# A change to a kernel

A Trainium2 kernel in raw Bass. Each change is traced through the code before it is run; then its result is given, and at the end why.

## The inputs

From the reference program:

~~~python
kernel_name = 'mk_rec_standalone_d1_rec_r8_7b5d07'
_drawn_inputs = setup_inputs
def setup_inputs(seed: int=0):
    np.random.seed(seed)
    _w = jnp.asarray
    def _rec_inputs():
        import jax
        import jax.numpy as jnp
        _rk = jax.random.key(seed)
        r_padded_embeddings = -0.000161372 + 0.999968 * jax.random.normal(jax.random.fold_in(_rk, 1), (512, 200, 128), jnp.float32)
        r_lengths = jax.random.randint(jax.random.fold_in(_rk, 2), (512,), 1, 200, jnp.int32)
        return (r_padded_embeddings, r_lengths)
    r_padded_embeddings, r_lengths = _rec_inputs()
    def _L0_rec_setup():
        import jax, jax.numpy as jnp
        import numpy as np
        LN_EPS = 1e-05
        key = jax.random.key(seed)
        k1, k2, k3 = jax.random.split(key, 3)
        B, L, D = (512, 200, 128)
        padded_embeddings = jax.random.normal(k1, (B, L, D), dtype=jnp.float32)
        lengths = jnp.maximum(jax.random.randint(k2, (B,), 0, L), 1).astype(jnp.int64)
        w_att = jax.random.normal(k3, (D,), dtype=jnp.float32) * (1.0 / np.sqrt(D))
        b_att = jnp.zeros((1,), dtype=jnp.float32)
        ln_gamma = jnp.ones((D,), dtype=jnp.float32)
        ln_beta = jnp.zeros((D,), dtype=jnp.float32)
        return {'padded_embeddings': padded_embeddings, 'lengths': lengths, 'w_att': w_att, 'b_att': b_att, 'ln_gamma': ln_gamma, 'ln_beta': ln_beta}
    _L0_rec_all = _L0_rec_setup()
    _L0_rec_in = {k: v for k, v in _L0_rec_all.items() if k in ('w_att', 'b_att', 'ln_gamma', 'ln_beta')}
    del _L0_rec_all
    return {'r_padded_embeddings': r_padded_embeddings, 'r_lengths': r_lengths, 'L0_rec_w_att': _L0_rec_in['w_att'], 'L0_rec_b_att': _L0_rec_in['b_att'], 'L0_rec_ln_gamma': _L0_rec_in['ln_gamma'], 'L0_rec_ln_beta': _L0_rec_in['ln_beta']}
def setup_inputs(seed=0):
    import zlib
    import numpy as np
    out = dict(_drawn_inputs(seed))
    spreads = {'L0_rec_ln_gamma': (1.0, 0.2), 'L0_rec_ln_beta': (0.0, 0.1)}
    factors = {}
    for name, (base, spread) in spreads.items():
        noise = np.random.default_rng([zlib.crc32(name.encode()), seed]).standard_normal(out[name].shape)
        drawn = base * np.exp(spread * noise) if base else spread * noise
        out[name] = jnp.asarray(drawn.astype(out[name].dtype))
    for name, factor in factors.items():
        out[name] = (out[name] * factor).astype(out[name].dtype)
    return out
~~~

## The kernel

This version passes the check below.

~~~python
from contextlib import ExitStack
import concourse.bass as bass
from concourse import mybir
ALU = mybir.AluOpType
ACT = mybir.ActivationFunctionType
AX_X = mybir.AxisListType.X
F32 = mybir.dt.float32
I32 = mybir.dt.int32
P = 128
LN_EPS = 1e-5
MASKED = -3.0e38
def attention_pool_layernorm(nc, x, lengths, w_att, b_att, ln_gamma, ln_beta, out):
    B, L, D = x.shape
    SEGS = 8
    ROWS = L // SEGS
    TB = P // SEGS
    TILES = B // TB
    PB = 2 * TB
    GROUPS = P // PB
    SLOTS = 2 * GROUPS
    ROUNDS = TILES // SLOTS
    BUFS = 4
    QUAD = 32
    LAST, LAST_ROUND = TILES - 1, ROUNDS - 1
    LAST_PAIR = TILES // 2 - 1
    FIRST_LOADS = ((0, 8), (8, 17), (17, ROWS))
    LOADS = ((0, ROWS),)
    LATE_LOADS = ((0, 12), (12, ROWS))
    LAST_LOADS = ((0, 9), (9, 17), (17, 22), (22, ROWS))
    POOL_PARTS = ((3, 8), (8, 12))
    LAST_POOL_PARTS = ((3, 9),)
    POOL_FIRST, POOL_ROWS = 3, 9
    END_SPREADS = ((0, 5), (5, 14), (14, ROWS))
    HEAD = 6
    def tile(g, i):
        return SLOTS * g + i
    def pair_of(g, i):
        return GROUPS * g + i // 2
    def since(g, i, n):
        return not isinstance(g, int) or tile(g, i) >= n
    def is_first(g, i):
        return isinstance(g, int) and tile(g, i) == 0
    def is_last(g, i):
        return isinstance(g, int) and tile(g, i) == LAST
    def is_late(g, i):
        return isinstance(g, int) and tile(g, i) == LAST - 1
    def loads_of(g, i):
        return (FIRST_LOADS if is_first(g, i) else LAST_LOADS if is_last(g, i) else
                LATE_LOADS if is_late(g, i) else LOADS)
    def pool_parts_of(g, i):
        return LAST_POOL_PARTS if is_last(g, i) else POOL_PARTS
    def dve_rows_of(g, i):
        parts = pool_parts_of(g, i)
        return [j for j in range(ROWS) if not parts[0][0] <= j < parts[-1][1]]
    def load_with(g, i, j):
        return [k for k, (lo, hi) in enumerate(loads_of(g, i)) if lo <= j < hi][0]
    def each_tile(eng, step):
        for t in range(HEAD):
            step(0, t)
        with eng.Fori(0, LAST_ROUND) as g:
            for i in range(HEAD, HEAD + SLOTS):
                step(g, i)
        for i in range(HEAD, SLOTS):
            step(LAST_ROUND, i)
    assert L % SEGS == 0 and D == P and PB == 32 and TILES % SLOTS == 0 and SLOTS % BUFS == 0
    x_tiles = x.rearrange("(t b) (s j) d -> t (b s) (j d)", b=TB, s=SEGS)
    out_rounds = out.rearrange("(g p) d -> p g d", p=P)
    len_tiles = lengths.rearrange("(t b) -> t b", b=TB)
    with ExitStack() as ctx:
        def sb(name, shape, dt=F32):
            return ctx.enter_context(nc.sbuf_tensor(name, shape, dt))
        def psum(name, shape):
            return ctx.enter_context(nc.psum_tensor(name, shape, F32))
        def sem(name):
            return ctx.enter_context(nc.semaphore(name))
        xs = [sb(f"x_slot{s}", [P, ROWS, D]) for s in range(SLOTS)]
        ones = sb("ones", [1, P])
        rows_in = sb("rows_in", [1, 3 * D + 1])
        w_rep = sb("w_rep", [P, D])
        rest_rep = sb("rest_rep", [P, 2 * D + 1])
        gamma_rep, beta_rep, b_rep = rest_rep[:, 0:D], rest_rep[:, D:2 * D], rest_rep[:, 2 * D:2 * D + 1]
        ident = sb("ident", [P, P])
        sel = sb("sel", [P, 3 * TB])
        fold = sb("fold", [P, PB])
        len_i = sb("len_i", [TILES, TB], I32)
        len_f = sb("len_f", [TILES, TB])
        len_off = sb("len_off", [TILES, TB])
        len_end = sb("len_end", [TILES, TB])
        len_exp = sb("len_exp", [TILES, TB, SEGS])
        pos = sb("pos", [P, ROWS])
        is_pad = sb("is_pad", [P, TILES, ROWS])
        dve_prods = sb("dve_prods", [P, 2, len(dve_rows_of(LAST_ROUND, SLOTS - 1)), D])
        pool_prods = sb("pool_prods", [P, 2, POOL_ROWS, D])
        scores = sb("scores", [P, BUFS, ROWS])
        masked = sb("masked", [P, BUFS, ROWS])
        seg_max = sb("seg_max", [P, 2, QUAD])
        turned = sb("turned", [P, 2, QUAD])
        neg_batch_max = sb("neg_batch_max", [P, 2, QUAD // SEGS])
        neg_max = sb("neg_max", [P, 2, QUAD])
        probs = sb("probs", [P, BUFS, ROWS])
        seg_sum = sb("seg_sum", [P, BUFS])
        weights = sb("weights", [P, BUFS, ROWS, PB])
        partial = sb("partial", [P, 2, D])
        raw = sb("raw", [P, ROUNDS, D])
        stats = sb("stats", [P, 6])
        mean_var = sb("mean_var", [P, 2])
        var = sb("var", [P, ROUNDS])
        eps_z2 = sb("eps_z2", [P, ROUNDS])
        std = sb("std", [P, ROUNDS])
        rstd = sb("rstd", [P, ROUNDS])
        scaled = sb("scaled", [P, ROUNDS, D])
        result = sb("result", [P, ROUNDS, D])
        vec_ps = psum("vec_ps", [P, 512])
        w_ps, gamma_ps = vec_ps[:, 0:D], vec_ps[:, D:2 * D]
        penalty = psum("penalty", [P, 2 * 512])[:, :].rearrange("p (t j) -> p t j", t=TILES)[:, :, 0:ROWS]
        partial_ps = [psum(f"partial_ps{k}", [P, 512]) for k in range(2)]
        raw_ps = psum("raw_ps", [P, 512])
        z_ps = psum("z_ps", [P, 512])
        len_ps = raw_ps[:, 0:TILES]
        w_landed = sem("w_landed")
        len_landed = sem("len_landed")
        rest_landed = sem("rest_landed")
        ones_made = sem("ones_made")
        select_step = sem("select_step")
        consts_made = sem("consts_made")
        zeros_written = sem("zeros_written")
        setup_step = sem("setup_step")
        len_exp_ready = sem("len_exp_ready")
        len_p_ready = sem("len_p_ready")
        w_ps_ready = sem("w_ps_ready")
        w_rep_ready = sem("w_rep_ready")
        rest_ps_ready = sem("rest_ps_ready")
        rest_rep_ready = sem("rest_rep_ready")
        x_landed = [sem(f"x_landed{s}") for s in range(SLOTS)]
        x_first_landed = [sem(f"x_first_landed{k}") for k in range(1, len(FIRST_LOADS))]
        x_late_landed = [sem(f"x_late_landed{k}") for k in range(1, len(LATE_LOADS))]
        x_end_landed = [sem(f"x_end_landed{k}") for k in range(1, len(LAST_LOADS))]
        is_pad_ready = sem("is_pad_ready")
        penalty_ready = sem("penalty_ready")
        gamma_ps_ready = sem("gamma_ps_ready")
        dve_scores = sem("dve_scores")
        prods_ready = sem("prods_ready")
        act_scores = sem("act_scores")
        masked_ready = sem("masked_ready")
        seg_max_ready = sem("seg_max_ready")
        turned_ready = sem("turned_ready")
        batch_max_ready = sem("batch_max_ready")
        neg_max_ready = sem("neg_max_ready")
        probs_ready = sem("probs_ready")
        weights_ready = sem("weights_ready")
        end_weights_ready = sem("end_weights_ready")
        tiles_summed = sem("tiles_summed")
        partial_copied = sem("partial_copied")
        raw_summed = sem("raw_summed")
        z_summed = sem("z_summed")
        raw_copied = sem("raw_copied")
        stats_ready = sem("stats_ready")
        mean_var_ready = sem("mean_var_ready")
        eps_z2_ready = sem("eps_z2_ready")
        std_ready = sem("std_ready")
        rstd_ready = sem("rstd_ready")
        var_ready = sem("var_ready")
        scaled_ready = sem("scaled_ready")
        result_ready = sem("result_ready")
        out_written = sem("out_written")
        def row_vector(v):
            return v.rearrange("(o d) -> o d", o=1)
        def landed_of(g, i, k):
            if k == 0:
                return x_landed[i % SLOTS]
            return (x_first_landed if is_first(g, i) else x_late_landed if is_late(g, i) else x_end_landed)[k - 1]
        def wait_landed(eng, g, i, k):
            eng.wait_ge(landed_of(g, i, k), 16 * (g + i // SLOTS + 1) if k == 0 else 16)
        def of_round(buf, g):
            return buf[:, bass.ds(g, 1), :].rearrange("p o d -> p (o d)")
        block = ctx.enter_context(nc.Block())
        @block.sync
        def _(sp):
            def load(g, i):
                s = i % SLOTS
                for k, (lo, hi) in enumerate(loads_of(g, i)):
                    sp.dma_start(xs[s][:, lo:hi, :].rearrange("p j d -> p (j d)"),
                                 x_tiles[tile(g, i), :, lo * D:hi * D]).then_inc(landed_of(g, i, k), 16)
            for i in range(SLOTS):
                load(0, i)
            with sp.Fori(1, LAST_ROUND) as g:
                for i in range(SLOTS):
                    sp.wait_ge(tiles_summed, tile(g, i) - SLOTS + 1)
                    load(g, i)
            for i in range(SLOTS):
                sp.wait_ge(tiles_summed, tile(LAST_ROUND, i) - SLOTS + 1)
                load(LAST_ROUND, i)
            sp.wait_ge(result_ready, LAST_ROUND)
            sp.dma_start(out_rounds[:, 0:LAST_ROUND, :], result[:, 0:LAST_ROUND, :]).then_inc(out_written, 16)
            sp.wait_ge(result_ready, ROUNDS)
            sp.dma_start(out_rounds[:, LAST_ROUND, :], result[:, LAST_ROUND, :]).then_inc(out_written, 16)
            sp.wait_ge(out_written, 2 * 16)
        @block.gpsimd
        def _(pool):
            pool.memset(ident[:, :], 1.0).then_inc(select_step, 1)
            pool.memset(sel[:, :], 1.0).then_inc(select_step, 1)
            pool.wait_ge(select_step, 2)
            pool.affine_select(out=ident[:, :], in_=ident[:, :], compare_op=ALU.is_equal, fill=0.0, base=0,
                               pattern=[[-1, P]], channel_multiplier=1).then_inc(consts_made, 1)
            pool.affine_select(out=sel[:, :], in_=sel[:, :], compare_op=ALU.is_ge, fill=0.0, base=SEGS * TB,
                               pattern=[[-SEGS, 3 * TB]], channel_multiplier=1).then_inc(select_step, 1)
            pool.wait_ge(select_step, 3)
            pool.affine_select(out=sel[:, :], in_=sel[:, :], compare_op=ALU.is_ge, fill=0.0,
                               base=SEGS - 1 - SEGS * TB,
                               pattern=[[SEGS, 3 * TB]], channel_multiplier=-1).then_inc(consts_made, 1)
            pool.iota(pos[:, :], pattern=[[1, ROWS]], base=0, channel_multiplier=ROWS,
                      allow_small_or_imprecise_dtypes=True).then_inc(consts_made, 1)
            pool.iota(len_off[:, :], pattern=[[L, TB]], base=0, channel_multiplier=0,
                      allow_small_or_imprecise_dtypes=True).then_inc(consts_made, 1)
            pool.memset(seg_max[:, :, :], 0.0).then_inc(zeros_written, 1)
            for b in range(BUFS):
                other = (1 - b % 2) * TB
                pool.memset(weights[:, b, :, other:other + TB], 0.0).then_inc(zeros_written, 1)
            pool.wait_ge(consts_made, 4)
            pool.wait_ge(zeros_written, 1 + BUFS)
            pool.wait_ge(w_rep_ready, 1)
            def multiply(g, i):
                if since(g, i, 2):
                    pool.wait_ge(act_scores, tile(g, i) - 1)
                waited = -1
                for lo, hi in pool_parts_of(g, i):
                    k = load_with(g, i, hi - 1)
                    if k > waited:
                        wait_landed(pool, g, i, k)
                        waited = k
                    pool.tensor_tensor(pool_prods[:, i % 2, lo - POOL_FIRST:hi - POOL_FIRST, :],
                                       xs[i % SLOTS][:, lo:hi, :],
                                       w_rep[:, :].unsqueeze(1).to_broadcast([P, hi - lo, D]),
                                       ALU.mult).then_inc(prods_ready, 1)
            def spread(g, i):
                b, half = i % BUFS, i % 2
                pool.wait_ge(probs_ready, tile(g, i) + 1)
                if since(g, i, BUFS):
                    pool.wait_ge(tiles_summed, tile(g, i) - BUFS + 1)
                pool.tensor_tensor(
                    weights[:, b, :, half * TB:(half + 1) * TB],
                    probs[:, b, :].unsqueeze(2).to_broadcast([P, ROWS, TB]),
                    sel[:, TB:2 * TB].unsqueeze(1).to_broadcast([P, ROWS, TB]),
                    ALU.mult).then_inc(weights_ready, 1)
            def step(g, i):
                multiply(g, i)
                if since(g, i, 3) and not is_last(g, i):
                    spread(g, i - 3)
                if is_late(g, i) or is_last(g, i):
                    spread(g, i - 2)
            each_tile(pool, step)
            spread(LAST_ROUND, SLOTS - 2)
        @block.scalar
        def _(act):
            act.dma_start(rows_in[:, 0:D], row_vector(w_att)).then_inc(w_landed, 16)
            act.dma_start(len_i[:, :], len_tiles).then_inc(len_landed, 16)
            act.dma_start(rows_in[:, D:2 * D], row_vector(ln_gamma)).then_inc(rest_landed, 16)
            act.dma_start(rows_in[:, 2 * D:3 * D], row_vector(ln_beta)).then_inc(rest_landed, 16)
            act.dma_start(rows_in[:, 3 * D:3 * D + 1], row_vector(b_att)).then_inc(rest_landed, 16)
            act.wait_ge(w_ps_ready, 1)
            act.copy(w_rep[:, :], z_ps[:, 0:D]).then_inc(w_rep_ready, 1)
            def sum_row(g, i, j):
                prods = pool_prods[:, i % 2, j - POOL_FIRST, :]
                done = act.activation(prods, prods, ACT.Copy, accum_out=scores[:, i % BUFS, j:j + 1])
                if j == pool_parts_of(g, i)[-1][1] - 1:
                    done.then_inc(act_scores, 1)
            def exponentials(g, i, chain):
                b = i % BUFS
                if since(g, i, BUFS):
                    act.wait_ge(z_summed, pair_of(g, i) - 1)
                act.wait_ge(neg_max_ready, chain + 1)
                act.activation(probs[:, b, :], masked[:, b, :], ACT.Exp, bias=neg_max[:, i // 2 % 2, i % 2:i % 2 + 1],
                               accum_out=seg_sum[:, b:b + 1]).then_inc(probs_ready, 1)
            def add_penalty():
                act.wait_ge(rest_rep_ready, 1)
                act.wait_ge(is_pad_ready, 1)
                act.activation(penalty, is_pad[:, :, :], ACT.Identity, bias=b_rep, scale=MASKED).then_inc(penalty_ready, 1)
            def copy_raw(g):
                act.wait_ge(stats_ready, g + 1)
                act.copy(of_round(raw, g), raw_ps[:, 0:D]).then_inc(raw_copied, 1)
            def copy_partial(g, i):
                half = i // 2 % 2
                act.wait_ge(tiles_summed, tile(g, i) + 2)
                act.copy(partial[:, half, :], partial_ps[half][:, 0:D]).then_inc(partial_copied, 1)
            def square_z(g):
                act.wait_ge(z_summed, GROUPS * (g + 1))
                act.activation(eps_z2[:, bass.ds(g, 1)], z_ps[:, 0:1], ACT.Square,
                               scale=LN_EPS ** 0.5).then_inc(eps_z2_ready, 1)
            def step(g, i):
                if since(g, i, BUFS):
                    act.wait_ge(masked_ready, pair_of(g, i) - 1)
                for n, (lo, hi) in enumerate(pool_parts_of(g, i)):
                    act.wait_ge(prods_ready, 2 * tile(g, i) + n + 1)
                    for j in range(lo, hi):
                        sum_row(g, i, j)
                    if n == 0 and is_first(g, i):
                        act.wait_ge(rest_ps_ready, 1)
                        act.copy(rest_rep[:, :], z_ps[:, D:3 * D + 1]).then_inc(rest_rep_ready, 1)
                    if n == 0 and is_last(g, i):
                        exponentials(g, i - 1, LAST_PAIR)
                    elif n == 0 and since(g, i, 2) and i % 2 == 0:
                        exponentials(g, i - 2, pair_of(g, i) - 1)
                        exponentials(g, i - 1, pair_of(g, i) - 1)
                    elif n == 0 and since(g, i, 5) and i % 2 == 1:
                        copy_partial(g, i - 5)
                if is_first(g, i):
                    add_penalty()
                if since(g, i, SLOTS) and i % SLOTS == 3:
                    square_z(g + i // SLOTS - 1)
                if since(g, i, SLOTS) and i % SLOTS == 4:
                    copy_raw(g + i // SLOTS - 1)
            each_tile(act, step)
            copy_partial(LAST_ROUND, SLOTS - 6)
            copy_partial(LAST_ROUND, SLOTS - 4)
            exponentials(LAST_ROUND, SLOTS - 1, LAST_PAIR + 1)
            def deviation(g):
                act.wait_ge(eps_z2_ready, g + 1)
                if g == LAST_ROUND:
                    act.wait_ge(mean_var_ready, ROUNDS)
                    variance = mean_var[:, 1:2]
                else:
                    act.wait_ge(var_ready, g + 1)
                    variance = var[:, g:g + 1]
                act.activation(std[:, g:g + 1], variance, ACT.Sqrt,
                               bias=eps_z2[:, g:g + 1]).then_inc(std_ready, 1)
            for g in range(LAST_ROUND):
                deviation(g)
            square_z(LAST_ROUND)
            copy_partial(LAST_ROUND, SLOTS - 2)
            deviation(LAST_ROUND)
        @block.tensor
        def _(pe):
            pe.wait_ge(ones_made, 1)
            pe.wait_ge(w_landed, 16)
            pe.matmul(z_ps[:, 0:D], ones[:, :], rows_in[:, 0:D], start=True, stop=True)
            pe.matmul(w_ps, ones[:, :], rows_in[:, 0:D], start=True, stop=True).then_inc(w_ps_ready, 1)
            pe.wait_ge(rest_landed, 3 * 16)
            pe.wait_ge(w_rep_ready, 1)
            pe.matmul(z_ps[:, D:3 * D + 1], ones[:, :], rows_in[:, D:3 * D + 1],
                      start=True, stop=True).then_inc(rest_ps_ready, 1)
            pe.wait_ge(consts_made, 4)
            pe.wait_ge(len_exp_ready, 1)
            pe.matmul(len_ps, len_exp[:, :, :].rearrange("t b s -> t (b s)"),
                      ident[0:TILES, 0:TILES], start=True, stop=True).then_inc(len_p_ready, 1)
            def weighted_sums(g, i):
                half, b = i % 2, i % BUFS
                into = partial_ps[i // 2 % 2]
                if half == 0 and since(g, i, BUFS):
                    pe.wait_ge(partial_copied, pair_of(g, i) - 1)
                if not is_last(g, i):
                    pe.wait_ge(weights_ready, tile(g, i) + 1)
                for j in range(ROWS):
                    if is_last(g, i):
                        for n, (lo, hi) in enumerate(END_SPREADS):
                            if j == lo:
                                pe.wait_ge(end_weights_ready, n + 1)
                    m = half * ROWS + j
                    q = m % GROUPS
                    done = pe.matmul(into[PB * q:PB * (q + 1), 0:D], weights[:, b, j, :],
                                     xs[i % SLOTS][:, j, :],
                                     start=(m < GROUPS), stop=(m >= 2 * ROWS - GROUPS))
                done.then_inc(tiles_summed, 1)
            def sum_z(g, i):
                q, b = i // 2 % GROUPS, i % BUFS
                rows = slice(PB * q, PB * (q + 1))
                if q == 0 and since(g, i, SLOTS):
                    pe.wait_ge(eps_z2_ready, g + i // SLOTS)
                pe.wait_ge(probs_ready, tile(g, i) + 2)
                pe.matmul(z_ps[rows, 0:1], sel[:, TB:3 * TB], seg_sum[:, b:b + 1], start=True, stop=False)
                pe.matmul(z_ps[rows, 0:1], sel[:, 0:2 * TB], seg_sum[:, b + 1:b + 2],
                          start=False, stop=True).then_inc(z_summed, 1)
            def fold_groups(g, i):
                q = i // 2 % GROUPS
                if q == 0 and since(g, i, SLOTS):
                    pe.wait_ge(raw_copied, g + i // SLOTS)
                pe.wait_ge(partial_copied, pair_of(g, i) + 1)
                pe.matmul(raw_ps[PB * q:PB * (q + 1), 0:D], fold[:, :], partial[:, i // 2 % 2, :],
                          start=True, stop=True).then_inc(raw_summed, 1)
            def step(g, i):
                if is_last(g, i):
                    sum_z(g, i - 1)
                weighted_sums(g, i)
                if i % 2 == 1 and not is_last(g, i):
                    sum_z(g, i - 1)
                if i % 2 == 0 and since(g, i, 2):
                    fold_groups(g, i - 2)
            each_tile(pe, step)
            fold_groups(LAST_ROUND, SLOTS - 2)
        @block.vector
        def _(dve):
            def expand_lengths():
                dve.wait_ge(len_landed, 16)
                dve.tensor_copy(len_f[:, :], len_i[:, :]).then_inc(setup_step, 1)
                dve.wait_ge(setup_step, 2)
                dve.tensor_tensor(len_end[:, :], len_f[:, :], len_off[:, :], ALU.add).then_inc(setup_step, 1)
                dve.wait_ge(setup_step, 3)
                dve.tensor_copy(len_exp[:, :, :],
                                len_end[:, :].unsqueeze(2).to_broadcast([TILES, TB, SEGS])).then_inc(len_exp_ready, 1)
            def find_padding():
                dve.wait_ge(len_p_ready, 1)
                dve.tensor_tensor(is_pad[:, :, :], pos[:, :].unsqueeze(1).to_broadcast([P, TILES, ROWS]),
                                  len_ps.unsqueeze(2).to_broadcast([P, TILES, ROWS]),
                                  ALU.is_ge).then_inc(is_pad_ready, 1)
                dve.wait_ge(rest_rep_ready, 1)
                dve.tensor_copy(gamma_ps, gamma_rep).then_inc(gamma_ps_ready, 1)
            def score_rows(g, i, lo, hi):
                rows = dve_rows_of(g, i)
                waited = max([load_with(g, i, j) for j in rows[:lo]], default=-1)
                for n, j in list(enumerate(rows))[lo:hi]:
                    k = load_with(g, i, j)
                    if k > waited:
                        wait_landed(dve, g, i, k)
                        waited = k
                    done = dve.tensor_tensor_reduce(dve_prods[:, i % 2, n, :], xs[i % SLOTS][:, j, :],
                                                    w_ps, 1.0, 0.0, ALU.mult, ALU.add,
                                                    scores[:, i % BUFS, j:j + 1])
                    if j == rows[-1]:
                        done.then_inc(dve_scores, 1)
            def mask(c, g, i, n):
                b = i % BUFS
                dve.wait_ge(dve_scores, tile(g, i) + n)
                dve.wait_ge(act_scores, tile(g, i) + n)
                dve.tensor_tensor(masked[:, b:b + n, :], scores[:, b:b + n, :], penalty[:, bass.ds(tile(g, i), n), :],
                                  ALU.add).then_inc(masked_ready, 1)
            def segment_max(c, g, i, n):
                b, h, v = i % BUFS, i % 2, i // 2 % 2
                dve.wait_ge(masked_ready, c + 1)
                dve.tensor_reduce(seg_max[:, v, h:h + n], masked[:, b:b + n, :], AX_X,
                                  ALU.max).then_inc(seg_max_ready, 1)
            def turn(c, g, i, n):
                v = i // 2 % 2
                dve.wait_ge(seg_max_ready, c + 1)
                dve.transpose(turned[:, v, :], seg_max[:, v, :]).then_inc(turned_ready, 1)
            def across_segments(c, g, i, n):
                v = i // 2 % 2
                dve.wait_ge(turned_ready, c + 1)
                dve.tensor_reduce(neg_batch_max[:, v, :], turned[:, v, :].rearrange("p (b s) -> p b s", s=SEGS),
                                  AX_X, ALU.max, negate=True).then_inc(batch_max_ready, 1)
            def turn_back(c, g, i, n):
                v = i // 2 % 2
                dve.wait_ge(batch_max_ready, c + 1)
                dve.transpose(neg_max[:, v, :].rearrange("p (b s) -> p b s", s=SEGS),
                              neg_batch_max[:, v, :].unsqueeze(2).to_broadcast([P, QUAD // SEGS, SEGS])
                              ).then_inc(neg_max_ready, 1)
            CHAIN = (mask, segment_max, turn, across_segments, turn_back)
            def read_raw(g):
                dve.wait_ge(raw_summed, GROUPS * (g + 1))
                dve.bn_stats(stats[:, :], raw_ps[:, 0:D]).then_inc(stats_ready, 1)
            def moments(g):
                dve.bn_aggr(mean_var[:, :], stats[:, :]).then_inc(mean_var_ready, 1)
            def centre(g, r, gamma):
                dve.wait_ge(mean_var_ready, g + 1)
                dve.scalar_tensor_tensor(of_round(scaled, g), r, mean_var[:, 0:1], gamma,
                                         ALU.subtract, ALU.mult).then_inc(scaled_ready, 1)
            def reciprocals(lo, hi):
                dve.wait_ge(std_ready, hi)
                dve.reciprocal(rstd[:, lo:hi], std[:, lo:hi]).then_inc(rstd_ready, 1)
            def normalise(g):
                dve.wait_ge(rstd_ready, 1 if g < LAST_ROUND else 2)
                dve.wait_ge(scaled_ready, g + 1)
                dve.scalar_tensor_tensor(result[:, g, :], scaled[:, g, :], rstd[:, g:g + 1], beta_rep,
                                         ALU.mult, ALU.add).then_inc(result_ready, 1)
            dve.memset(ones[:, :], 1.0).then_inc(ones_made, 1)
            dve.wait_ge(consts_made, 4)
            dve.tensor_reduce(fold[:, :], ident[:, :].rearrange("p (q c) -> p c q", q=GROUPS), AX_X,
                              ALU.add).then_inc(setup_step, 1)
            dve.wait_ge(w_ps_ready, 1)
            CHAIN_AT = 6
            def step(g, i):
                links = ()
                if is_last(g, i):
                    links, c, first, n = CHAIN, LAST_PAIR, i - 1, 1
                elif i % 2 == 0 and since(g, i, 2):
                    links, c, first, n = CHAIN, pair_of(g, i) - 1, i - 2, 2
                score_rows(g, i, 0, CHAIN_AT)
                for m, link in enumerate(links):
                    link(c, g, first, n)
                    score_rows(g, i, CHAIN_AT + m, CHAIN_AT + m + 1)
                done, s, last_row = g + i // SLOTS - 1, i % SLOTS, len(dve_rows_of(g, i)) - 1
                in_rounds = since(g, i, SLOTS)
                score_rows(g, i, CHAIN_AT + len(links), last_row - 1)
                if in_rounds and s == 5:
                    dve.wait_ge(stats_ready, done + 1)
                score_rows(g, i, last_row - 1, last_row)
                if in_rounds and s == 5:
                    moments(done)
                    dve.wait_ge(mean_var_ready, done + 1)
                score_rows(g, i, last_row, last_row + 1)
                if in_rounds and s == 4:
                    read_raw(done)
                if in_rounds and s == 5:
                    dve.tensor_copy(var[:, bass.ds(done, 1)], mean_var[:, 1:2]).then_inc(var_ready, 1)
                    dve.wait_ge(raw_copied, done + 1)
                    centre(done, of_round(raw, done), gamma_ps)
                if is_first(g, i):
                    expand_lengths()
                    find_padding()
                if isinstance(g, int) and tile(g, i) == 1:
                    dve.wait_ge(penalty_ready, 1)
                    dve.wait_ge(gamma_ps_ready, 1)
                    dve.wait_ge(zeros_written, 1)
            each_tile(dve, step)
            for link in CHAIN[:-1]:
                link(LAST_PAIR + 1, LAST_ROUND, SLOTS - 1, 1)
            dve.wait_ge(probs_ready, LAST)
            turn_back(LAST_PAIR + 1, LAST_ROUND, SLOTS - 1, 1)
            dve.wait_ge(probs_ready, TILES)
            dve.wait_ge(tiles_summed, LAST - BUFS + 1)
            b, half = LAST % BUFS, LAST % 2
            for lo, hi in END_SPREADS:
                dve.tensor_tensor(
                    weights[:, b, lo:hi, half * TB:(half + 1) * TB],
                    probs[:, b, lo:hi].unsqueeze(2).to_broadcast([P, hi - lo, TB]),
                    sel[:, TB:2 * TB].unsqueeze(1).to_broadcast([P, hi - lo, TB]),
                    ALU.mult).then_inc(end_weights_ready, 1)
            reciprocals(0, LAST_ROUND)
            for g in range(LAST_ROUND):
                normalise(g)
            g = LAST_ROUND
            read_raw(g)
            dve.wait_ge(stats_ready, ROUNDS)
            moments(g)
            dve.wait_ge(scaled_ready, LAST_ROUND)
            centre(g, raw_ps[:, 0:D], gamma_rep)
            reciprocals(g, ROUNDS)
            normalise(g)
_INS = ['r_padded_embeddings', 'r_lengths', 'L0_rec_w_att', 'L0_rec_b_att', 'L0_rec_ln_gamma', 'L0_rec_ln_beta']
def kernel(**inputs):
    import numpy as _np
    import concourse.bacc as _bacc
    from concourse import mybir as _mybir
    from concourse.bass_utils import run_bass_kernel_spmd as _run
    nc = _bacc.Bacc("TRN2", target_bir_lowering=False, num_devices=1)
    arrays, args = {}, []
    for name in _INS:
        a = _np.ascontiguousarray(inputs[name])
        arrays[f"in_{name}_dram"] = a
        args.append(nc.dram_tensor(f"in_{name}_dram", a.shape, _mybir.dt.from_np(a.dtype), kind="ExternalInput").ap())
    B, _, D = inputs['r_padded_embeddings'].shape
    args.append(nc.dram_tensor("out_dram", (B, D), _mybir.dt.float32, kind="ExternalOutput").ap())
    attention_pool_layernorm(nc, *args)
    r = _run(nc, [arrays], core_ids=[0])
    return r.results[0]["out_dram"]
~~~

## The check

Each version is built for the chip and then run in the instruction-level simulator with its race detector on. The run must end, and the outputs must be finite and agree with the reference within bounds. A version can fail by a data race, a semaphore race, a deadlock, NaN or inf, wrong values, a read of memory that it has not written, or a refusal by the build. The simulator fills memory that was never written with NaN and refuses most reads of bytes that still belong to an earlier tile. The race detector takes semaphore waits and drains, with what follows from them, as order. Queue order serves between TensorE's matmuls and transposes, except in the row-tile case below; on another engine it does not order a compute instruction's write after an earlier compute instruction's read, whatever the distance. It also counts as data races, when nothing orders them, two engines on one PSUM bank and 32-partition quadrant, reads included; two matmuls from different row tiles of one tiling mode into one bank and quadrant; and two Pool instructions in which different Q7 cores both read or both write the same 16 partitions, the cores being counted from each operand's start partition. A wait on an engine's compute instruction covers its earlier compute instructions. Most reads of SBUF or PSUM bytes last written under another tensor's name are refused, padding included.

## Change 1, to the kernel above

~~~diff
--- before.py
+++ after.py
@@ -28,7 +28,7 @@
     LATE_LOADS = ((0, 12), (12, ROWS))
     LAST_LOADS = ((0, 9), (9, 17), (17, 22), (22, ROWS))
     POOL_PARTS = ((3, 8), (8, 12))
-    LAST_POOL_PARTS = ((3, 9),)
+    LAST_POOL_PARTS = ((3, 6), (6, 9))
     POOL_FIRST, POOL_ROWS = 3, 9
     END_SPREADS = ((0, 5), (5, 14), (14, ROWS))
     HEAD = 6
@@ -43,7 +43,7 @@
     def is_last(g, i):
         return isinstance(g, int) and tile(g, i) == LAST
     def is_late(g, i):
-        return isinstance(g, int) and tile(g, i) == LAST - 1
+        return g == LAST_ROUND if isinstance(g, int) else i >= SLOTS
     def loads_of(g, i):
         return (FIRST_LOADS if is_first(g, i) else LAST_LOADS if is_last(g, i) else
                 LATE_LOADS if is_late(g, i) else LOADS)
@@ -104,14 +104,14 @@
         raw = sb("raw", [P, ROUNDS, D])
         stats = sb("stats", [P, 6])
         mean_var = sb("mean_var", [P, 2])
-        var = sb("var", [P, ROUNDS])
+        moments_kept = sb("moments_kept", [P, ROUNDS, 2])
         eps_z2 = sb("eps_z2", [P, ROUNDS])
         std = sb("std", [P, ROUNDS])
         rstd = sb("rstd", [P, ROUNDS])
         scaled = sb("scaled", [P, ROUNDS, D])
         result = sb("result", [P, ROUNDS, D])
         vec_ps = psum("vec_ps", [P, 512])
-        w_ps, gamma_ps = vec_ps[:, 0:D], vec_ps[:, D:2 * D]
+        w_ps = vec_ps[:, 0:D]
         penalty = psum("penalty", [P, 2 * 512])[:, :].rearrange("p (t j) -> p t j", t=TILES)[:, :, 0:ROWS]
         partial_ps = [psum(f"partial_ps{k}", [P, 512]) for k in range(2)]
         raw_ps = psum("raw_ps", [P, 512])
@@ -133,11 +133,10 @@
         rest_rep_ready = sem("rest_rep_ready")
         x_landed = [sem(f"x_landed{s}") for s in range(SLOTS)]
         x_first_landed = [sem(f"x_first_landed{k}") for k in range(1, len(FIRST_LOADS))]
-        x_late_landed = [sem(f"x_late_landed{k}") for k in range(1, len(LATE_LOADS))]
+        x_rest_landed = [sem(f"x_rest_landed{s}") for s in range(SLOTS - 1)]
         x_end_landed = [sem(f"x_end_landed{k}") for k in range(1, len(LAST_LOADS))]
         is_pad_ready = sem("is_pad_ready")
         penalty_ready = sem("penalty_ready")
-        gamma_ps_ready = sem("gamma_ps_ready")
         dve_scores = sem("dve_scores")
         prods_ready = sem("prods_ready")
         act_scores = sem("act_scores")
@@ -159,18 +158,26 @@
         eps_z2_ready = sem("eps_z2_ready")
         std_ready = sem("std_ready")
         rstd_ready = sem("rstd_ready")
-        var_ready = sem("var_ready")
+        moments_kept_ready = sem("moments_kept_ready")
         scaled_ready = sem("scaled_ready")
+        end_scaled_ready = sem("end_scaled_ready")
         result_ready = sem("result_ready")
+        end_result_ready = sem("end_result_ready")
         out_written = sem("out_written")
         def row_vector(v):
             return v.rearrange("(o d) -> o d", o=1)
         def landed_of(g, i, k):
             if k == 0:
                 return x_landed[i % SLOTS]
-            return (x_first_landed if is_first(g, i) else x_late_landed if is_late(g, i) else x_end_landed)[k - 1]
+            return (x_first_landed[k - 1] if is_first(g, i) else x_end_landed[k - 1] if is_last(g, i) else
+                    x_rest_landed[i % SLOTS])
         def wait_landed(eng, g, i, k):
-            eng.wait_ge(landed_of(g, i, k), 16 * (g + i // SLOTS + 1) if k == 0 else 16)
+            if k == 0:
+                eng.wait_ge(landed_of(g, i, k), 16 * (g + i // SLOTS + 1))
+            elif isinstance(g, int):
+                eng.wait_ge(landed_of(g, i, k), 16)
+            else:
+                eng.wait_ge(landed_of(g, i, k), 16 * (g // (LAST_ROUND - 1) + 1))
         def of_round(buf, g):
             return buf[:, bass.ds(g, 1), :].rearrange("p o d -> p (o d)")
         block = ctx.enter_context(nc.Block())
@@ -178,7 +185,7 @@
         def _(sp):
             def load(g, i):
                 s = i % SLOTS
-                for k, (lo, hi) in enumerate(loads_of(g, i)):
+                for k, (lo, hi) in enumerate(loads_of(g, i) if isinstance(g, int) else LOADS):
                     sp.dma_start(xs[s][:, lo:hi, :].rearrange("p j d -> p (j d)"),
                                  x_tiles[tile(g, i), :, lo * D:hi * D]).then_inc(landed_of(g, i, k), 16)
             for i in range(SLOTS):
@@ -192,7 +199,7 @@
                 load(LAST_ROUND, i)
             sp.wait_ge(result_ready, LAST_ROUND)
             sp.dma_start(out_rounds[:, 0:LAST_ROUND, :], result[:, 0:LAST_ROUND, :]).then_inc(out_written, 16)
-            sp.wait_ge(result_ready, ROUNDS)
+            sp.wait_ge(end_result_ready, 1)
             sp.dma_start(out_rounds[:, LAST_ROUND, :], result[:, LAST_ROUND, :]).then_inc(out_written, 16)
             sp.wait_ge(out_written, 2 * 16)
         @block.gpsimd
@@ -235,8 +242,8 @@
             def spread(g, i):
                 b, half = i % BUFS, i % 2
                 pool.wait_ge(probs_ready, tile(g, i) + 1)
-                if since(g, i, BUFS):
-                    pool.wait_ge(tiles_summed, tile(g, i) - BUFS + 1)
+                if since(g, i, BUFS - 1):
+                    pool.wait_ge(tiles_summed, tile(g, i) - BUFS + 2)
                 pool.tensor_tensor(
                     weights[:, b, :, half * TB:(half + 1) * TB],
                     probs[:, b, :].unsqueeze(2).to_broadcast([P, ROWS, TB]),
@@ -246,10 +253,21 @@
                 multiply(g, i)
                 if since(g, i, 3) and not is_last(g, i):
                     spread(g, i - 3)
-                if is_late(g, i) or is_last(g, i):
+                if isinstance(g, int) and tile(g, i) == LAST - 1:
                     spread(g, i - 2)
+                    spread(g, i - 1)
             each_tile(pool, step)
             spread(LAST_ROUND, SLOTS - 2)
+            pool.wait_ge(moments_kept_ready, LAST_ROUND)
+            for g in range(LAST_ROUND):
+                pool.wait_ge(raw_copied, g + 1)
+                pool.scalar_tensor_tensor(scaled[:, g, :], raw[:, g, :], moments_kept[:, g, 0:1], gamma_rep,
+                                          ALU.subtract, ALU.mult).then_inc(scaled_ready, 1)
+            pool.wait_ge(rstd_ready, 1)
+            for g in range(LAST_ROUND):
+                pool.wait_ge(scaled_ready, g + 1)
+                pool.scalar_tensor_tensor(result[:, g, :], scaled[:, g, :], rstd[:, g:g + 1], beta_rep,
+                                          ALU.mult, ALU.add).then_inc(result_ready, 1)
         @block.scalar
         def _(act):
             act.dma_start(rows_in[:, 0:D], row_vector(w_att)).then_inc(w_landed, 16)
@@ -275,8 +293,9 @@
                 act.wait_ge(rest_rep_ready, 1)
                 act.wait_ge(is_pad_ready, 1)
                 act.activation(penalty, is_pad[:, :, :], ACT.Identity, bias=b_rep, scale=MASKED).then_inc(penalty_ready, 1)
-            def copy_raw(g):
-                act.wait_ge(stats_ready, g + 1)
+            def keep_round(g):
+                act.wait_ge(mean_var_ready, g + 1)
+                act.copy(of_round(moments_kept, g), mean_var[:, :]).then_inc(moments_kept_ready, 1)
                 act.copy(of_round(raw, g), raw_ps[:, 0:D]).then_inc(raw_copied, 1)
             def copy_partial(g, i):
                 half = i // 2 % 2
@@ -287,6 +306,8 @@
                 act.activation(eps_z2[:, bass.ds(g, 1)], z_ps[:, 0:1], ACT.Square,
                                scale=LN_EPS ** 0.5).then_inc(eps_z2_ready, 1)
             def step(g, i):
+                if is_last(g, i):
+                    copy_partial(g, i - 5)
                 if since(g, i, BUFS):
                     act.wait_ge(masked_ready, pair_of(g, i) - 1)
                 for n, (lo, hi) in enumerate(pool_parts_of(g, i)):
@@ -307,20 +328,19 @@
                     add_penalty()
                 if since(g, i, SLOTS) and i % SLOTS == 3:
                     square_z(g + i // SLOTS - 1)
-                if since(g, i, SLOTS) and i % SLOTS == 4:
-                    copy_raw(g + i // SLOTS - 1)
+                if since(g, i, SLOTS) and i % SLOTS == 5:
+                    keep_round(g + i // SLOTS - 1)
             each_tile(act, step)
-            copy_partial(LAST_ROUND, SLOTS - 6)
+            exponentials(LAST_ROUND, SLOTS - 1, LAST_PAIR + 1)
             copy_partial(LAST_ROUND, SLOTS - 4)
-            exponentials(LAST_ROUND, SLOTS - 1, LAST_PAIR + 1)
             def deviation(g):
                 act.wait_ge(eps_z2_ready, g + 1)
                 if g == LAST_ROUND:
                     act.wait_ge(mean_var_ready, ROUNDS)
                     variance = mean_var[:, 1:2]
                 else:
-                    act.wait_ge(var_ready, g + 1)
-                    variance = var[:, g:g + 1]
+                    act.wait_ge(moments_kept_ready, g + 1)
+                    variance = moments_kept[:, g, 1:2]
                 act.activation(std[:, g:g + 1], variance, ACT.Sqrt,
                                bias=eps_z2[:, g:g + 1]).then_inc(std_ready, 1)
             for g in range(LAST_ROUND):
@@ -330,6 +350,8 @@
             deviation(LAST_ROUND)
         @block.tensor
         def _(pe):
+            for i in range(HEAD):
+                pass
             pe.wait_ge(ones_made, 1)
             pe.wait_ge(w_landed, 16)
             pe.matmul(z_ps[:, 0:D], ones[:, :], rows_in[:, 0:D], start=True, stop=True)
@@ -401,8 +423,6 @@
                 dve.tensor_tensor(is_pad[:, :, :], pos[:, :].unsqueeze(1).to_broadcast([P, TILES, ROWS]),
                                   len_ps.unsqueeze(2).to_broadcast([P, TILES, ROWS]),
                                   ALU.is_ge).then_inc(is_pad_ready, 1)
-                dve.wait_ge(rest_rep_ready, 1)
-                dve.tensor_copy(gamma_ps, gamma_rep).then_inc(gamma_ps_ready, 1)
             def score_rows(g, i, lo, hi):
                 rows = dve_rows_of(g, i)
                 waited = max([load_with(g, i, j) for j in rows[:lo]], default=-1)
@@ -448,18 +468,9 @@
                 dve.bn_stats(stats[:, :], raw_ps[:, 0:D]).then_inc(stats_ready, 1)
             def moments(g):
                 dve.bn_aggr(mean_var[:, :], stats[:, :]).then_inc(mean_var_ready, 1)
-            def centre(g, r, gamma):
-                dve.wait_ge(mean_var_ready, g + 1)
-                dve.scalar_tensor_tensor(of_round(scaled, g), r, mean_var[:, 0:1], gamma,
-                                         ALU.subtract, ALU.mult).then_inc(scaled_ready, 1)
             def reciprocals(lo, hi):
                 dve.wait_ge(std_ready, hi)
                 dve.reciprocal(rstd[:, lo:hi], std[:, lo:hi]).then_inc(rstd_ready, 1)
-            def normalise(g):
-                dve.wait_ge(rstd_ready, 1 if g < LAST_ROUND else 2)
-                dve.wait_ge(scaled_ready, g + 1)
-                dve.scalar_tensor_tensor(result[:, g, :], scaled[:, g, :], rstd[:, g:g + 1], beta_rep,
-                                         ALU.mult, ALU.add).then_inc(result_ready, 1)
             dve.memset(ones[:, :], 1.0).then_inc(ones_made, 1)
             dve.wait_ge(consts_made, 4)
             dve.tensor_reduce(fold[:, :], ident[:, :].rearrange("p (q c) -> p c q", q=GROUPS), AX_X,
@@ -484,20 +495,14 @@
                 score_rows(g, i, last_row - 1, last_row)
                 if in_rounds and s == 5:
                     moments(done)
-                    dve.wait_ge(mean_var_ready, done + 1)
                 score_rows(g, i, last_row, last_row + 1)
                 if in_rounds and s == 4:
                     read_raw(done)
-                if in_rounds and s == 5:
-                    dve.tensor_copy(var[:, bass.ds(done, 1)], mean_var[:, 1:2]).then_inc(var_ready, 1)
-                    dve.wait_ge(raw_copied, done + 1)
-                    centre(done, of_round(raw, done), gamma_ps)
                 if is_first(g, i):
                     expand_lengths()
                     find_padding()
                 if isinstance(g, int) and tile(g, i) == 1:
                     dve.wait_ge(penalty_ready, 1)
-                    dve.wait_ge(gamma_ps_ready, 1)
                     dve.wait_ge(zeros_written, 1)
             each_tile(dve, step)
             for link in CHAIN[:-1]:
@@ -514,16 +519,18 @@
                     sel[:, TB:2 * TB].unsqueeze(1).to_broadcast([P, hi - lo, TB]),
                     ALU.mult).then_inc(end_weights_ready, 1)
             reciprocals(0, LAST_ROUND)
-            for g in range(LAST_ROUND):
-                normalise(g)
             g = LAST_ROUND
             read_raw(g)
             dve.wait_ge(stats_ready, ROUNDS)
             moments(g)
-            dve.wait_ge(scaled_ready, LAST_ROUND)
-            centre(g, raw_ps[:, 0:D], gamma_rep)
+            dve.wait_ge(mean_var_ready, ROUNDS)
+            dve.scalar_tensor_tensor(scaled[:, g, :], raw_ps[:, 0:D], mean_var[:, 0:1], gamma_rep,
+                                     ALU.subtract, ALU.mult).then_inc(end_scaled_ready, 1)
             reciprocals(g, ROUNDS)
-            normalise(g)
+            dve.wait_ge(rstd_ready, 2)
+            dve.wait_ge(end_scaled_ready, 1)
+            dve.scalar_tensor_tensor(result[:, g, :], scaled[:, g, :], rstd[:, g:g + 1], beta_rep,
+                                     ALU.mult, ALU.add).then_inc(end_result_ready, 1)
 _INS = ['r_padded_embeddings', 'r_lengths', 'L0_rec_w_att', 'L0_rec_b_att', 'L0_rec_ln_gamma', 'L0_rec_ln_beta']
 def kernel(**inputs):
     import numpy as _np
~~~

### Trace

1. The diff, hunk by hunk.
 - `LAST_POOL_PARTS` becomes two parts, (3,6) and (6,9).
 - `is_late` covers all of round 3 for an int `g`, and any `i >= SLOTS` for a loop `g`.
 - `var` [P,4] becomes `moments_kept` [P,4,2]; `gamma_ps` and its semaphore go.
 - `x_late_landed` becomes seven `x_rest_landed`. `landed_of` and `wait_landed` are rewritten, with a loop threshold for k=1. New: `moments_kept_ready`, `end_scaled_ready`, `end_result_ready`.
 - SP `load` takes `LOADS` under a loop `g`, and the last store waits on `end_result_ready`.
 - Pool: `spread` waits for one more tile, tile 30 spreads three tiles, and a centring and normalising tail is added.
 - Activation: `keep_round` at slot 5 replaces `copy_raw` at slot 4; a `copy_partial` moves to the start of tile 31; the tail is reordered; `deviation` reads `moments_kept`.
 - PE: an empty Python loop.
 - DVE: the gamma copy, `var` copy, `centre` and `normalise` are removed; the last round is written out inline.

2. Constants. B=512, L=200, D=128 give ROWS=25, TB=16, TILES=32, GROUPS=4, SLOTS=8, ROUNDS=4, LAST=31, LAST_ROUND=3, LAST_PAIR=15. `each_tile` runs tiles 0..5 with int g=0, then loop g=0,1,2 with i=6..13 (tiles 6..13, 14..21, 22..29), then tiles 30 and 31 with g=3.

3. Last pool parts. `multiply` for tile 31 gives `prods_ready` two increments, 63 and 64; Activation waits on `2 * tile(g, i) + n + 1` = 63, then 64. Both parts lie in load (0,9). Row 8 carries the `act_scores` increment. The DVE rows stay 0..2 and 9..24, 19 rows. The counts agree.

4. Who increments `x_rest_landed`? SP's first group is `load(0, i)`. Tile 0 has `FIRST_LOADS`, with `x_first_landed` for k=1,2. Tiles 1..7 have `is_late(0, i)` = (0 == 3) = False, so they take `LOADS`, one DMA, k=0. The loop `Fori(1, LAST_ROUND)` passes a loop `g`, so `loads_of(g, i) if isinstance(g, int) else LOADS` again gives one DMA with k=0 on `x_landed[s]`. Only `load(LAST_ROUND, i)` for i=0..6 has k=1 on `x_rest_landed[i]`, and it adds 16 once to it. Each such semaphore therefore goes from 0 to 16, once, in round 3.

5. Who waits on it? In the consumer loop i=8..13 makes `is_late` true, so `loads_of` is ((0,12),(12,25)). Pool's `hi - 1` is 7, then 11, so k=0 in both parts. DVE's rows are 0,1,2,12..24, and row 12 has k=1. `wait_landed` takes its last branch: `16 * (g // (LAST_ROUND - 1) + 1)`, where LAST_ROUND - 1 = 2.
 - g=0 (tiles 8..13, round 1): 16 * (0 + 1) = 16.
 - g=1 (tiles 16..21): 16.
 - g=2 (tiles 24..29, round 3): 16 * (1 + 1) = 32.
 The totals produced by step 4 are 0 through rounds 1 and 2, and 16 in round 3.

6. Can the g=0 wait be met by an early round 3 load? At tile 8 (g=0, i=8), `score_rows(g, i, 0, CHAIN_AT)` covers rows 0,1,2,12,13,14. At row 12 it waits `x_rest_landed[0] >= 16`. `load(3, 0)` comes after SP's whole loop and after `tiles_summed >= 24 - 8 + 1` = 17.
 How far can `tiles_summed` get? The mask chain for tiles 6 and 7 is issued within DVE's step for tile 8, after that score call. `neg_max_ready` has then reached 3, from the chains at tiles 2, 4 and 6, so probabilities exist only for tiles 0..5. PE's `weights_ready` wait for tile 6 is never met, and `tiles_summed` stops at no more than 6. SP needs `tiles_summed` >= 7 for tile 14 in its loop, and 17 for `load(3, 0)`. DVE waits for SP, SP for PE, PE for Pool, Pool for Activation, and Activation for DVE's chain. The circle closes on every schedule. Even past it, the threshold of 32 at g=2 has no producer.

7. Does anything stop the run before that? Indices: `x_rest_landed[i % 8]` uses 0..5 in the loop and 6 for tile 30, inside seven. Whether the builder lowers `g // 2` on a loop value is not shown by the printed lines; the Trainium skill does not say.

8. Races in the part that runs, tiles 0..7. `spread` for tile t now waits `tiles_summed >= t - 2`, stricter than the t - 3 that slot reuse needs; at t=3 it asks for 1, which PE gives without tile 3. With the gamma copy gone, DVE no longer waits on `rest_rep_ready`, but `penalty_ready` at tile 1 follows Activation's `add_penalty`, which waits on it. The DVE reads of `w_ps` and `penalty` meet no new writer in those banks. No new race appears there.

9. Later parts, briefly. `keep_round` reads `mean_var` after `mean_var_ready`; the next `bn_aggr` is a round later, behind DVE waits on `act_scores` from later Activation instructions, which cover the copy. `raw_ps` is read by Activation after `bn_stats` finished, and `fold_groups` at q=0 still waits `raw_copied`. PE's step for tile 8r+2 can await it, since `keep_round` in step 8r+5 needs `tiles_summed` only to 8r+2, reached by tile 8r+1.

10. Pool tail and end order. At tile 30 Pool spreads 27, 28 and 29, then 30 after the loop, so each tile is spread once. `copy_partial` for tile 26 waits for 28 summed tiles and frees PE for tile 30. The Pool `scalar_tensor_tensor` operands are all in SBUF (`raw`, `moments_kept`, `gamma_rep`, `beta_rep`), which respects the Trainium skill's rule in "PSUM — Partial Sum Buffer" that GpSimd cannot touch PSUM. Whether the builder takes that instruction on Pool is not settled by the printed lines.

11. Weighing. The certain fault is the k=1 wait under a loop `g`: it asks for 16 at tile 8, while the only increment sits behind 17 summed tiles and at most 6 can be summed. It is met on every schedule, before any of the new tail runs. A build refusal over `g // 2` or the Pool instruction is only a possibility. The forecast is a deadlock with DVE stopped at row 12 of tile 8.

Verdict before the run: it deadlocks (chance of passing: 3 in 100).

### Result

The version was refused by the build.

~~~text
ValueError: I-345: Engine Pool is invalid for TensorScalarPtr instruction. Must be DVE. A scalar_tensor_tensor runs only on the Vector engine (DVE), and the compiler refuses the program. Use nc.vector.scalar_tensor_tensor
  line 548, in kernel: attention_pool_layernorm(nc, *args)
  line 205, in attention_pool_layernorm: @block.gpsimd
  line 264, in _: pool.scalar_tensor_tensor(scaled[:, g, :], raw[:, g, :], moments_kept[:, g, 0:1], gamma_rep,
~~~

## Trying a fix

The message names the first Pool `scalar_tensor_tensor`, reached while the gpsimd block is built: `scaled[:, g, :]` from `raw` and `moments_kept`. That form runs only on DVE. Change 1 moved the centring of rounds 0..2 to Pool; the `result` line below it has the same slip. Step 10 left this unsettled. A repair must split both forms into Pool `tensor_tensor` instructions, a form this kernel already uses there, with completion waits between dependent ones; this keeps the work off DVE.
The build stopped before DVE, so the fault of steps 4 to 6 still stands: `x_rest_landed` is awaited at 16, 16, 32 but gets one 16, in round 3. Splitting the loads of slots 0..5 in SP's loop too gives 16, 32, 48, which `16 * (g + 1)` awaits without a division.

~~~diff
--- before.py
+++ after.py
@@ -178,5 +178,5 @@
                 eng.wait_ge(landed_of(g, i, k), 16)
             else:
-                eng.wait_ge(landed_of(g, i, k), 16 * (g // (LAST_ROUND - 1) + 1))
+                eng.wait_ge(landed_of(g, i, k), 16 * (g + 1))
         def of_round(buf, g):
             return buf[:, bass.ds(g, 1), :].rearrange("p o d -> p (o d)")
@@ -186,5 +186,6 @@
             def load(g, i):
                 s = i % SLOTS
-                for k, (lo, hi) in enumerate(loads_of(g, i) if isinstance(g, int) else LOADS):
+                for k, (lo, hi) in enumerate(loads_of(g, i) if isinstance(g, int) else
+                                             LATE_LOADS if i < HEAD else LOADS):
                     sp.dma_start(xs[s][:, lo:hi, :].rearrange("p j d -> p (j d)"),
                                  x_tiles[tile(g, i), :, lo * D:hi * D]).then_inc(landed_of(g, i, k), 16)
@@ -260,13 +261,21 @@
             spread(LAST_ROUND, SLOTS - 2)
             pool.wait_ge(moments_kept_ready, LAST_ROUND)
+            pool.wait_ge(raw_copied, LAST_ROUND)
+            kept_shape = [P, LAST_ROUND, D]
+            kept = scaled[:, 0:LAST_ROUND, :]
+            pool.tensor_tensor(kept, raw[:, 0:LAST_ROUND, :],
+                               moments_kept[:, 0:LAST_ROUND, 0:1].to_broadcast(kept_shape),
+                               ALU.subtract).then_inc(scaled_ready, 1)
+            pool.wait_ge(scaled_ready, 1)
+            pool.tensor_tensor(kept, kept, gamma_rep.unsqueeze(1).to_broadcast(kept_shape),
+                               ALU.mult).then_inc(scaled_ready, 1)
+            pool.wait_ge(rstd_ready, 1)
+            pool.wait_ge(scaled_ready, 2)
+            pool.tensor_tensor(kept, kept, rstd[:, 0:LAST_ROUND].unsqueeze(2).to_broadcast(kept_shape),
+                               ALU.mult).then_inc(scaled_ready, 1)
+            pool.wait_ge(scaled_ready, 3)
             for g in range(LAST_ROUND):
-                pool.wait_ge(raw_copied, g + 1)
-                pool.scalar_tensor_tensor(scaled[:, g, :], raw[:, g, :], moments_kept[:, g, 0:1], gamma_rep,
-                                          ALU.subtract, ALU.mult).then_inc(scaled_ready, 1)
-            pool.wait_ge(rstd_ready, 1)
-            for g in range(LAST_ROUND):
-                pool.wait_ge(scaled_ready, g + 1)
-                pool.scalar_tensor_tensor(result[:, g, :], scaled[:, g, :], rstd[:, g:g + 1], beta_rep,
-                                          ALU.mult, ALU.add).then_inc(result_ready, 1)
+                pool.tensor_tensor(result[:, g, :], scaled[:, g, :], beta_rep,
+                                   ALU.add).then_inc(result_ready, 1)
         @block.scalar
         def _(act):
~~~

Pool then issues only `tensor_tensor` in its tail, each dependent one behind a full `scaled_ready` count, and `result_ready` still reaches 3. Slots 0..5 get their second load in rounds 1, 2 and 3, as the consumer loop awaits; slot 6 is split only for tile 30, where the wait is 16. New risks are the broadcast shapes and a race in the reordered end that the refusal hid. The recounted orders hold, so a pass is likely. Chance of passing: 85 in 100.

The patched version passed the check.

The run confirms that the two cures together pass; it tests neither alone and was not on a chip. The patch cures the refusal and supplies the missing increments. It gives up the two-operation Pool instructions and the round-by-round `raw_copied` waits, and it splits the loop loads of slots 0..5 as well, where the change had left those whole. Whether `g // (LAST_ROUND - 1)` would build stays open. The split into Pool `tensor_tensor` instructions is one repair and not the only one, although the try says "must": giving both forms back to `dve` would also meet the rule, but it would take back the move to Pool.

## Why change 1 failed

The deciding rule comes from the message: a `scalar_tensor_tensor` runs only on the Vector engine. The memory of the operands is not at issue, since all of them are in SBUF. Before the change, `centre` and `normalise` issued this instruction through `dve`, which kept it legal.

A second fault was waiting behind the refusal. A wait for at least a count needs enough increments that can arrive without the waiting engine going on. Before the change, tiles 8 to 29 were loaded whole and waited only on `x_landed`, whose threshold `16 * (g + i // SLOTS + 1)` grows with the one load of each round. That protected these lines.

On a chip. The build refuses this version, so no program exists and nothing reaches a chip.

The trace in hindsight. Step 10 says nothing false but stops short. It checked that the operands of the Pool `scalar_tensor_tensor` were in SBUF and then left "Whether the builder takes that instruction on Pool" open. Step 11 is the false one: it forecast a deadlock, met on every schedule, and ranked a refusal as only a possibility. The printed code gave a warning: before the change every `scalar_tensor_tensor` was issued by `dve`, while `pool` issued only `tensor_tensor`, `memset`, `iota` and `affine_select`. That is a hint; the rule itself appears in the message. Because the build precedes any execution, a refusal outranks the deadlock that step 11 called first.

Steps 4 to 6 recount correctly. The deadlock is sound by the code but was not run, since the refusal came first and the patched version removes it. The doubt in step 7 over `g // 2` stays open: the refusal came before the DVE body that holds this wait, and the patched version has no division there.

To carry over. When a change moves an instruction from the Vector engine to Pool, check that the instruction itself is legal there, `scalar_tensor_tensor` being Vector only, as well as where its operands lie. Settle that question before forecasting a deadlock, since a version that the build refuses never reaches one.
